# A change to a kernel

A Trainium2 kernel in raw Bass. Each change is traced through the code before it is run; then its result is given, and at the end why.

## The inputs

The reference program's inputs, by name, type and shape:

~~~text
x: float32 [64, 128, 128]
ctx_1024: float32 [64, 77, 128]
fside_BxSxS2_0: float32 [64, 128, 77]
mask_BxSxS2_ff0: float32 [64, 128, 77]
L0_attn_w_qkv: float32 [384, 128]
L0_attn_w_swiglu: float32 [256, 128]
L0_attn_w_out: float32 [128, 128]
L0_xattn_Wq: float32 [128, 128]
L0_xattn_bq: float32 [128]
L0_xattn_Wk: float32 [128, 128]
L0_xattn_bk: float32 [128]
L0_xattn_Wv: float32 [128, 128]
L0_xattn_bv: float32 [128]
L0_xattn_Wo: float32 [128, 128]
L0_xattn_bo: float32 [128]
L0_ffn_router_w: float32 [8, 128]
L0_ffn_expert_bias: float32 [8]
L0_ffn_w1: float32 [8, 256, 128]
L0_ffn_w3: float32 [8, 256, 128]
L0_ffn_w2: float32 [8, 128, 256]
L0_ffn_sw1: float32 [2, 256, 128]
L0_ffn_sw3: float32 [2, 256, 128]
L0_ffn_sw2: float32 [2, 128, 256]
L1_attn_W_in: float32 [128, 512]
L1_attn_b_in: float32 [512]
L1_attn_conv_w: float32 [256, 1, 4]
L1_attn_conv_b: float32 [256]
L1_attn_x_proj_w: float32 [256, 48]
L1_attn_dt_proj_w: float32 [16, 256]
L1_attn_dt_bias: float32 [256]
L1_attn_A_log: float32 [256, 16]
L1_attn_D_param: float32 [256]
L1_attn_W_out: float32 [256, 128]
L1_attn_b_out: float32 [128]
L1_xattn_Wq: float32 [128, 1024]
L1_xattn_bq: float32 [1024]
L1_xattn_Wk: float32 [128, 1024]
L1_xattn_bk: float32 [1024]
L1_xattn_Wv: float32 [128, 1024]
L1_xattn_bv: float32 [1024]
L1_xattn_Wo: float32 [1024, 128]
L1_xattn_bo: float32 [128]
L1_xattn_ln_gamma: float32 [128]
L1_xattn_ln_beta: float32 [128]
L1_ffn_w_gate: float32 [512, 128]
L1_ffn_w_up: float32 [512, 128]
L1_ffn_w_down: float32 [128, 512]
~~~

## The kernel

This version passes the check below. Parts that the changes do not touch are left out, as marked.

~~~python
from contextlib import ExitStack
import numpy as np
import concourse.bass as bass
from concourse import mybir
F32 = mybir.dt.float32
BF16 = mybir.dt.bfloat16
U32 = mybir.dt.uint32
ALU = mybir.AluOpType
ACT = mybir.ActivationFunctionType
AX = mybir.AxisListType
ds = bass.ds
B, T, D = 64, 128, 128
S2 = 77
GB = 4
NG = B // GB
# ... lines 16 to 28 left out
        self.sem = sem
        self.per_pass = per_pass
    def at(self, done, k):
        return done * self.per_pass + k
# ... lines 33 to 42 left out
    def sb(self, name, shape, dt=F32):
        return self.ctx.enter_context(self.nc.sbuf_tensor(name, shape, dt))
# ... lines 45 to 48 left out
    def lasting(self, name, per_pass):
        return Signal(self.ctx.enter_context(self.nc.semaphore(name)), per_pass)
    def sig(self, name, per_pass=1):
        self.own.append(Signal(self.own_ctx.enter_context(self.nc.semaphore(name)), per_pass))
        return self.own[-1]
# ... lines 54 to 115 left out
        def sb(name, shape, dt=F32):
            return ctx.enter_context(nc.sbuf_tensor(name, shape, dt))
# ... lines 118 to 120 left out
        def sig(name, per_pass=1):
            return core.sig(name, per_pass)
# ... lines 123 to 177 left out
        added = sig("a_added")
        measured = sig("a_measured")
# ... lines 180 to 469 left out
def phase_cross0(core):
# ... lines 471 to 475 left out
    with ExitStack() as ctx:
        def sb(name, shape, dt=F32):
            return ctx.enter_context(nc.sbuf_tensor(name, shape, dt))
        def ps(name, shape, dt=F32):
            return ctx.enter_context(nc.psum_tensor(name, shape, dt))
        core.next_signals()
        def sig(name, per_pass=1):
            return core.sig(name, per_pass)
# ... lines 484 to 503 left out
        y_ps = s_ps[:, quads - 1, 384:512]
        scores = s_ps[:, :, 0:per * S2].rearrange("p r (j s) -> p r j s", s=S2)
        prepared = sig("b_prepared", 2)
# ... lines 507 to 697 left out
        def _(pe):
# ... lines 699 to 734 left out
            def mix(i, s, j):
# ... lines 736 to 740 left out
                for r in range(quads):
                    cols = slice(32 * r, 32 * r + 32)
                    first = 32 * r + (128 - dk) * j
# ... lines 744 to 775 left out
def phase_moe(core):
    nc = core.nc
    with ExitStack() as ctx:
        table = [ctx.enter_context(nc.sbuf_tensor(f"m_table{n}", [128, TILES], U32)) for n in range(2)]
        core.y_dram = nc.dram_tensor("m_y_scratch", [2 * B * T, D], F32, kind="Internal").ap()
        route_and_share(core, table)
        run_experts(core, table, core.y_dram)
def route_and_share(core, table):
# ... lines 784 to 787 left out
    with ExitStack() as ctx:
        def sb(name, shape, dt=F32):
            return ctx.enter_context(nc.sbuf_tensor(name, shape, dt))
        def ps(name, shape, dt=F32):
            return ctx.enter_context(nc.psum_tensor(name, shape, dt))
        core.next_signals()
        def sig(name, per_pass=1):
            return core.sig(name, per_pass)
# ... lines 796 to 899 left out
        def _(act):
            def normalise(g):
# ... lines 902 to 904 left out
                for j in range(GB):
                    i = g * GB + j
                    last = nc.scalar.activation(xs[:, g % slots, 0, j, 0:D], x[:, i, :], ACT.Identity,
                                                bias=shift[:, i:i + 1], scale=core.rstd[:, i:i + 1])
# ... lines 909 to 1143 left out
def run_experts(core, table, y_dram):
    nc = core.nc
    halves = 2
    x_slots, w_slots, y_slots = 5, 3, 5
    with ExitStack() as ctx:
        def sb(name, shape, dt=F32):
            return ctx.enter_context(nc.sbuf_tensor(name, shape, dt))
        def ps(name, shape, dt=F32):
            return ctx.enter_context(nc.psum_tensor(name, shape, dt))
        core.next_signals()
        def sig(name, per_pass=1):
            return core.sig(name, per_pass)
# ... lines 1156 to 1170 left out
        up_ready = sig("e_up_ready", halves)
        silu_ready = sig("e_silu_ready", halves)
# ... lines 1173 to 1178 stand in the diff
            eng.wait_ge(slots[t % len(slots)].sem, slots[t % len(slots)].at(t // len(slots), 16))
        def all_scattered(eng, t):
# ... lines 1181 to 1183 left out
        def _(sp):
            for t in range(TILES):
                first = sp.value_load(table[0][0:1, t:t + 1], min_val=0, max_val=8 * REGION)
# ... lines 1187 to 1201 left out
            sp.wait_ge(core.landed["s"].sem, core.landed["s"].value)
            sp.wait_ge(core.landed["c"].sem, core.landed["c"].value)
# ... lines 1204 to 1216 left out
        def _(act):
            def copy_xT(t):
# ... lines 1219 to 1221 left out
                nc.scalar.activation(xT[:, t % 2, :], turn_ps[:, :], ACT.Copy).then_inc(xT_ready.sem, 1)
# ... lines 1223 to 1228 left out
            for t in range(TILES):
                if t + 1 < TILES:
# ... lines 1231 to 1236 stand in the diff
                landed(dve, x_in, t)
                if t >= y_slots:
# ... lines 1239 to 1252 left out
            for t in range(TILES):
                take_index(t)
                hidden(t, 0)
                if t >= 1:
# ... lines 1257 to 1262 stand in the diff
                landed(pe, x_in, t)
                if t >= 1:
                    pe.wait_ge(xT_ready.sem, xT_ready.at(t - 1, 1))
                for j in range(GB):
                    last = nc.tensor.transpose(turn_ps[:, j * 128:(j + 1) * 128], xg[:, t % x_slots, j, 0:D],
                                               core.ident[:, :])
# ... lines 1269 to 1297 left out
def phase_scan(core):
    nc = core.nc
    x = core.x
    halves, states, rank, taps = 2, 16, 16, 4
    deep = 4
# ... lines 1303 to 1315 left out
    with ExitStack() as ctx:
        def sb(name, shape, dt=F32):
            return ctx.enter_context(nc.sbuf_tensor(name, shape, dt))
        def ps(name, shape, dt=F32):
            return ctx.enter_context(nc.psum_tensor(name, shape, dt))
        core.next_signals()
# ... lines 1322 to 1332 stand in the diff
        conv = sb("s_conv", [128, halves, GB, T])
# ... lines 1334 to 1338 left out
        bc_rows = sb("s_bc_rows", [2 * states, GT])
# ... lines 1340 to 1345 left out
        read = sb("s_read", [128, deep, halves, GT])
        soft = conv_sig
        bc_dram = nc.dram_tensor("s_bc_scratch", [NG, 2 * states, GT], F32, kind="Internal").ap()
        decay = ps("s_decay_ps", [128, halves, GB, T])
        state = ps("s_state_ps", [128, halves, GT])
        y_ps = ps("s_y_ps", [128, halves, GT])
        f_ps = ps("s_f_ps", [128, 2, GT])
# ... lines 1353 to 1359 stand in the diff
        query_taken = sig("s_query_taken", 2)
        offset_ready = sig("s_offset_ready")
        offset_taken = sig("s_offset_taken")
        bias_ready = sig("s_bias_ready")
        bias_taken = sig("s_bias_taken")
# ... lines 1365 to 1369 left out
        combined = sig("s_combined", 3)
# ... lines 1371 to 1378 stand in the diff
        xT_ready = sig("s_xT_ready")
        z_ready = sig("s_z_ready", 4)
        z_copied = sig("s_z_copied", 4)
# ... lines 1382 to 1409 left out
        def ahead(g, n):
            return not isinstance(g, int) or g + n < NG
# ... lines 1412 to 1420 left out
        core.vp_dram = nc.dram_tensor("c_vp_scratch", [B * S2, 16 * 128], F32, kind="Internal").ap()
        lot_in = [sig(f"s_lot_in{n}", 16) for n in range(lot_slots)]
        core.lot_out = [sig(f"s_lot_out{n}", 16) for n in range(stages)]
# ... lines 1424 to 1444 left out
        fold_blocks = 8
        def head_rows(h):
            return slice(64 * (h % 2), 64 * (h % 2 + 1))
        def quad_of(w, k, m):
            return w[:, fold_blocks * m + 4 * k:fold_blocks * m + 4 * k + 4, :].rearrange("p h d -> p (h d)")
        block = ctx.enter_context(nc.Block())
# ... lines 1451 to 1466 stand in the diff
                             ).then_inc(bc_stored.sem, 16)
# ... lines 1468 to 1476 left out
            def load_c(g, c):
                slot = c_in[c % 2]
# ... lines 1479 to 1484 left out
                if c >= 2 or behind(g, 1):
                    sp.wait_ge(slot.sem, slot.at(g, 16 * (c // 2)))
                own = slice(states + per_chunk * c, states + per_chunk * (c + 1))
# ... lines 1488 to 1494 stand in the diff
            load_c(0, 0)
# ... lines 1496 to 1499 left out
            def load_lot(j):
                slot = lot_in[j % lot_slots]
                if j >= lot_slots:
                    sp.wait_ge(lot_made.sem, lot_made.at(parts * (j - lot_slots) + parts - 1, 1))
                    sp.wait_ge(slot.sem, slot.at(j // lot_slots, 0))
                sp.dma_start(lotT[:, j % lot_slots, 0:lot_width(j)],
                             core.ins["ctxT"].rearrange("p a s -> p (a s)")[:, 128 * j:128 * j + lot_width(j)]
                             ).then_inc(slot.sem, 16)
# ... lines 1508 to 1543 left out
        def _(pool):
# ... lines 1545 to 1548 left out
            nc.gpsimd.tensor_tensor(centre[:, :], centre[:, :], core.ident[:, :], ALU.add).then_inc(fold_laid.sem, 1)
# ... lines 1550 to 1555 left out
            nc.gpsimd.memset(xT[:, :, 0:taps - 1], 0.0).then_inc(cleared.sem, 1)
            nc.gpsimd.memset(dtT[:, :], 1.0).then_inc(cleared.sem, 1)
            def add_bo(g, s):
                pool.wait_ge(x_normed.sem, x_normed.at(g, 1))
                nc.gpsimd.tensor_tensor(x[:, ds(g * GB, GB), :], xs[:, :, :],
                                        core.w["s_bo"][:, :].unsqueeze(1).broadcast_to([128, GB, 128]),
# ... lines 1562 to 1572 stand in the diff
                if behind(g, 2):
# ... lines 1574 to 1593 left out
            def drive_state(g, s, n):
# ... lines 1595 to 1603 left out
                elif behind(g, 1):
                    pool.wait_ge(scanned.sem, scanned.at(g - 1, 2 * (states + n - drives + 1)))
# ... lines 1606 to 1608 left out
            def read_aside(g, n):
                k = aside.index(n)
                pool.wait_ge(scanned.sem, scanned.at(g, 2 * n + 2))
                slot = c_in[n // per_chunk % 2]
                pool.wait_ge(slot.sem, slot.at(g, 16 * (n // per_chunk // 2 + 1)))
                home = state_aside[:, (g * len(aside) + k) % 2, :, :]
                nc.gpsimd.tensor_tensor(home, home,
# ... lines 1616 to 1627 stand in the diff
                    if n == 7 and ahead(g, 1):
                        gate_res(g + 1, 1 - s)
                    if n == 12 and ahead(g, 1):
                        make_delta(g + 1, 1 - s)
                    if n == 13 and ahead(g, 1):
# ... lines 1633 to 1650 stand in the diff
                nc.scalar.activation(root[:, own], core.rstd[:, own], ACT.Sqrt).then_inc(rooted.sem, 1)
            def normalise(g, s):
                for n, batch in enumerate(batches):
# ... lines 1654 to 1658 left out
                for j in range(GB):
                    last = nc.scalar.activation(xs[:, j, :], x[:, g * GB + j, :], ACT.Identity,
                                                bias=shift[:, ds(g * GB + j, 1)],
                                                scale=core.rstd[:, ds(g * GB + j, 1)])
                last.then_inc(x_normed.sem, 1)
            def copy_xT(g, s):
                act.wait_ge(x_turned.sem, x_turned.at(g, 1))
                if isinstance(g, int) and g == 0:
# ... lines 1667 to 1669 left out
                nc.scalar.activation(xT[:, :, taps - 1:], f0_ps.rearrange("p (b t) -> p b t", t=T),
# ... lines 1671 to 1682 stand in the diff
                    act.wait_ge(res_ready.sem, res_ready.at(g, 0))
                nc.scalar.activation(res[:, m, :], f_ps[:, m, :], ACT.Identity,
                                     bias=core.w["s_b_in"][:, 2 + m:3 + m]).then_inc(z_copied.sem, 1)
            def tanh_conv(g, s):
                act.wait_ge(conv_fixed.sem, conv_fixed.at(g, 1))
                if behind(g, 1):
                    act.wait_ge(u_ready.sem, u_ready.at(g, 0))
                    act.wait_ge(delta_ready.sem, delta_ready.at(g, 0))
                nc.scalar.activation(conv_sig[:, :, :], conv[:, :, :, :].rearrange("p h b t -> p h (b t)"),
                                     ACT.Tanh, scale=0.5).then_inc(conv_th.sem, 1)
            def open_conv(g, s):
                act.wait_ge(conv_th.sem, conv_th.at(g, 1))
                nc.scalar.activation(conv_sig[:, :, :], conv_sig[:, :, :], ACT.Copy, scale=0.5,
                                     bias=0.5).then_inc(conv_gate.sem, 1)
            def tanh_res(g, s):
                act.wait_ge(z_copied.sem, z_copied.at(g, 4))
# ... lines 1699 to 1701 left out
            def open_res(g, s):
                act.wait_ge(res_th.sem, res_th.at(g, 1))
                nc.scalar.activation(res_gate[:, s, :, :], res_gate[:, s, :, :], ACT.Copy, scale=0.5,
                                     bias=0.5).then_inc(res_open.sem, 1)
            def copy_proj(g, s):
# ... lines 1707 to 1710 left out
                nc.scalar.activation(bc_rows[:, :], f0_ps[rows_bc, :], ACT.Copy).then_inc(proj_copied.sem, 1)
                nc.scalar.activation(dtT[0:rank, :], f0_ps[rows_dt, :], ACT.Copy).then_inc(proj_copied.sem, 1)
# ... lines 1713 to 1722 left out
            def soft_exp(g, s):
                act.wait_ge(raw_taken.sem, raw_taken.at(g, 1))
                nc.scalar.activation(soft[:, :, :], soft[:, :, :], ACT.Exp, scale=-1.0).then_inc(soft_steps.sem, 1)
            def soft_ln(g, s):
                act.wait_ge(soft_steps.sem, soft_steps.at(g, 1))
                nc.scalar.activation(soft[:, :, :], soft[:, :, :], ACT.Ln, bias=1.0).then_inc(soft_steps.sem, 1)
            def decay_state(g, s, n):
# ... lines 1730 to 1736 stand in the diff
                        act.wait_ge(scanned.sem, scanned.at(g, 2 * n - 1 + m))
                    elif behind(g, 1):
                        act.wait_ge(scanned.sem, scanned.at(g - 1, 2 * states - 1 + m))
                    nc.scalar.activation(
                        decay[:, m, :, 1:], delta[:, s, m, :].rearrange("p (b t) -> p b t", t=T)[:, :, 1:],
# ... lines 1742 to 1748 stand in the diff
                        tanh_res(g + 1, 1 - s)
                        open_res(g + 1, 1 - s)
                    if n == 2 and ahead(g, 2):
                        copy_xT(g + 2, s)
                    if n == 4 and ahead(g, 1):
                        copy_proj(g + 1, 1 - s)
                    if n == 6 and ahead(g, 1):
# ... lines 1756 to 1772 left out
            def take_lot(unit):
# ... lines 1774 to 1778 left out
                nc.scalar.activation(stage[0:lot_width(j), unit % stages, :], f_ps[0:lot_width(j), bank_of(unit), :],
                                     ACT.Copy).then_inc(lot_taken.sem, 1)
# ... lines 1781 to 1787 left out
            def take_keys(k):
                act.wait_ge(keys_ready.sem, keys_ready.at(0, k + 1))
                act.wait_ge(bias_ready.sem, bias_ready.at(0, 1))
                for m in range(2):
                    last = nc.scalar.activation(quad_of(wqk, k, m), state[:, m, :], ACT.Copy)
                last.then_inc(keys_taken.sem, 1)
            def take_values(k):
                act.wait_ge(values_ready.sem, values_ready.at(0, k + 1))
                act.wait_ge(offset_ready.sem, offset_ready.at(0, 1))
# ... lines 1797 to 1817 stand in the diff
            tanh_conv(0, 0)
            open_conv(0, 0)
            copy_res(0, 0, 0)
# ... lines 1821 to 1886 stand in the diff
                dve.wait_ge(folded.sem, folded.at(n, 1))
                nc.vector.scalar_tensor_tensor(gap[:, own], gap[:, own], D / 4.0, gap[:, own],
                                               ALU.mult, ALU.mult).then_inc(folded.sem, 1)
                dve.wait_ge(folded.sem, folded.at(n, 2))
                nc.vector.tensor_tensor(rstd, rstd, gap[:, own], ALU.add).then_inc(folded.sem, 1)
                dve.wait_ge(folded.sem, folded.at(n, 3))
                nc.vector.tensor_scalar(rstd, rstd, 1.0 / D, LN_EPS, ALU.mult, ALU.add).then_inc(folded.sem, 1)
                nc.vector.tensor_scalar(mean, mean, 0.5, None, ALU.mult)
            def refine(n):
                own = slice(batches[n].start * GB, batches[n].stop * GB)
                rstd = core.rstd[:, own]
                dve.wait_ge(rooted.sem, rooted.at(n, 1))
                nc.vector.reciprocal(root[:, own], root[:, own]).then_inc(folded.sem, 1)
                dve.wait_ge(folded.sem, folded.at(n, 5))
                nc.vector.tensor_tensor(gap[:, own], rstd, root[:, own], ALU.mult).then_inc(folded.sem, 1)
                dve.wait_ge(folded.sem, folded.at(n, 6))
                nc.vector.scalar_tensor_tensor(gap[:, own], gap[:, own], -0.5, root[:, own],
                                               ALU.mult, ALU.mult).then_inc(folded.sem, 1)
                dve.wait_ge(folded.sem, folded.at(n, 7))
                nc.vector.scalar_tensor_tensor(rstd, gap[:, own], 1.5, root[:, own],
                                               ALU.add, ALU.mult).then_inc(folded.sem, 1)
                dve.wait_ge(folded.sem, folded.at(n, 8))
                nc.vector.scalar_tensor_tensor(shift[:, own], core.mean[:, own], -1.0, rstd,
                                               ALU.mult, ALU.mult).then_inc(folded.sem, 1)
            combine(0)
            fold(0)
            combine(1)
# ... lines 1914 to 1927 stand in the diff
                    dve.wait_ge(keys_taken.sem, keys_taken.at(0, 2))
# ... lines 1929 to 1943 left out
            def read_state(g, s, n):
                dve.wait_ge(scanned.sem, scanned.at(g, 2 * n + 2))
                r = turn_of(g, n)
                if r >= deep:
                    dve.wait_ge(summed.sem, summed.at(0, r - deep + 1))
                if n % per_chunk == 0:
                    c = n // per_chunk
                    slot = c_in[c % 2]
                    dve.wait_ge(slot.sem, slot.at(g, 16 * (c // 2 + 1)))
# ... lines 1953 to 1962 left out
            def leave_group(g, s):
                dve.wait_ge(o_ready.sem, o_ready.at(g, 1))
                dve.wait_ge(bo_added.sem, bo_added.at(g, 1))
                here = x[:, ds(g * GB, GB), :].rearrange("p b d -> p (b d)")
                nc.vector.tensor_tensor(here, f1_ps, here, ALU.add).then_inc(x_steps.sem, 1)
            def body(g, s):
                for n in range(states):
# ... lines 1970 to 1975 stand in the diff
                        leave_group(g - 1, 1 - s)
# ... lines 1977 to 1980 left out
        def _(pe):
# ... lines 1982 to 1985 left out
            def bank_left(g, n, bank):
# ... lines 1987 to 1990 left out
                if bank == 0 and 8 <= n < 11 and ahead(g, 2):
                    pe.wait_ge(z_copied.sem, z_copied.at(g + 2, 1))
                if n >= 11 and ahead(g, 2):
                    pe.wait_ge(z_copied.sem, z_copied.at(g + 2, 3 + bank))
                if g == NG - 1 and bank == 1:
                    pe.wait_ge(x_steps.sem, x_steps.at(g - 1, 1))
            def make_lot(g, unit):
                j, part = unit // parts, unit % parts
                _, n, bank, _, _ = lot_at[unit]
                slot = lot_in[j % lot_slots]
                pe.wait_ge(slot.sem, slot.at(j // lot_slots, 16))
# ... lines 2002 to 2008 left out
            def turn(g, s):
                pe.wait_ge(x_normed.sem, x_normed.at(g, 1))
                lot_gone(g - 2, 0, 0)
                if behind(g, 1):
                    pe.wait_ge(z_copied.sem, z_copied.at(g - 1, 3))
                for j in range(GB):
                    last = nc.tensor.transpose(f0_ps[:, j * 128:(j + 1) * 128], xs[:, j, :], core.ident[:, :])
                last.then_inc(x_turned.sem, 1)
            def project_conv(g, s, m):
# ... lines 2018 to 2025 stand in the diff
                    last = nc.tensor.matmul(f_ps[:, m, :], tap_w[:, k, m * 128:(m + 1) * 128], xT[:, :, k:k + T],
                                            start=(k == 0), stop=(k == taps - 1))
                last.then_inc(z_ready.sem, 1)
            def project_res(g, s, m):
                if m == 0:
                    lot_gone(g - 2, 11, 0)
                pe.wait_ge(z_copied.sem, z_copied.at(g, m + 1))
                nc.tensor.matmul(f_ps[:, m, :], core.w["s_w_in"][:, 256 + m * 128:256 + (m + 1) * 128],
                                 xT[:, :, taps - 1:], start=True, stop=True).then_inc(z_ready.sem, 1)
            def project_bc(g, s):
# ... lines 2036 to 2039 left out
                else:
                    pe.wait_ge(z_copied.sem, z_copied.at(g, 3))
# ... lines 2042 to 2045 left out
            def project_dt(g, s):
# ... lines 2047 to 2051 left out
                if ahead(g, 1):
                    pe.wait_ge(z_copied.sem, z_copied.at(g, 4))
                for m in range(halves):
                    last = nc.tensor.matmul(f_ps[:, m, :], core.w["s_dt_proj"][:, m * 128:(m + 1) * 128],
                                            dtT[:, :], start=True, stop=True)
# ... lines 2057 to 2068 stand in the diff
                pe.wait_ge(read_out.sem, read_out.at(0, r + 1))
                for m in range(halves):
                    last = nc.tensor.matmul(y_ps[:, m, :], core.ident[:, :], read[:, r % deep, m, :],
# ... lines 2072 to 2080 left out
            def project_out(g, s):
                pe.wait_ge(y_ready.sem, y_ready.at(g, 1))
                if ahead(g, 2):
                    pe.wait_ge(z_copied.sem, z_copied.at(g + 2, 4))
# ... lines 2085 to 2134 left out
            def fold_bias():
                pe.wait_ge(query_taken.sem, query_taken.at(0, 2))
                for h in range(2 * fold_blocks):
                    b, rows = h // 2, head_rows(h)
                    last = nc.tensor.matmul(decay[:, h % 2, 1, b:b + 1], wqk[rows, b, :],
                                            core.w["c_bk"][rows, b:b + 1], start=True, stop=True)
                last.then_inc(bias_ready.sem, 1)
            def fold_keys(k):
                pe.wait_ge(query_taken.sem, query_taken.at(0, 2))
                if k >= 1:
                    pe.wait_ge(keys_taken.sem, keys_taken.at(0, k))
                for h in range(8 * k, 8 * k + 8):
                    b, rows = h // 2, head_rows(h)
                    last = nc.tensor.matmul(state[:, h % 2, 128 * (b % 4):128 * (b % 4 + 1)],
                                            wqk[rows, fold_blocks + b, :], wqk[rows, b, :], start=True, stop=True)
                last.then_inc(keys_ready.sem, 1)
            def fold_values(k):
                if k >= 1:
                    pe.wait_ge(values_taken.sem, values_taken.at(0, k))
                for h in range(8 * k, 8 * k + 8):
                    b, rows = h // 2, head_rows(h)
                    last = nc.tensor.matmul(y_ps[:, h % 2, 128 * (b % 4):128 * (b % 4 + 1)],
                                            wvo[rows, b, :], wvo[rows, fold_blocks + b, :], start=True, stop=True)
                last.then_inc(values_ready.sem, 1)
# ... lines 2159 to 2178 stand in the diff
            project_res(1, 1, 1)
            around(pe, body)
            project_out(NG - 1, 1)
def phase_cross1(core):
# ... lines 2183 to 2191 left out
    with ExitStack() as ctx:
        def sb(name, shape, dt=F32):
            return ctx.enter_context(nc.sbuf_tensor(name, shape, dt))
        def ps(name, shape, dt=F32):
            return ctx.enter_context(nc.psum_tensor(name, shape, dt))
        core.next_signals()
        def sig(name, per_pass=1):
            return core.sig(name, per_pass)
# ... lines 2200 to 2220 left out
        y_ps = turn_ps[:, 1, 0:128]
# ... lines 2222 to 2242 left out
        measured = sig("c_measured")
# ... lines 2244 to 2258 left out
        for i in range(-begin, B + 2):
            here = []
# ... lines 2261 to 2270 left out
        def _(sp):
# ... lines 2272 to 2279 left out
            def load_values(i):
# ... lines 2281 to 2283 left out
                slot = vp_in[i % vp_slots]
# ... lines 2285 to 2358 left out
        def _(act):
# ... lines 2360 to 2365 left out
            def take_key(u, n):
# ... lines 2367 to 2371 left out
                nc.scalar.activation(k[:, g % 2, h, :], f_ps[:, mine % 2, 0:GB * S2], ACT.Identity,
                                     bias=core.key_bias[:, h:h + 1]).then_inc(front_taken.sem, 1)
# ... lines 2374 to 2395 left out
            def step(i):
                early, middle, late = plan[i]
# ... lines 2398 to 2410 left out
        def _(dve):
# ... lines 2412 to 2463 left out
            def measure(i):
                dve.wait_ge(summed.sem, summed.at(i, 1))
                nc.vector.bn_stats(core.stats[:, i, :], x[:, i, :]).then_inc(measured.sem, 1)
# ... lines 2467 to 2493 left out
        def _(pe):
# ... lines 2495 to 2539 left out
            def mix(i):
                slot = vp_in[i % vp_slots]
# ... lines 2542 to 2547 left out
            def step(i):
                early, middle, late = plan[i]
# ... lines 2550 to 2562 left out
def phase_quantised(core):
# ... lines 2564 to 2571 left out
    with ExitStack() as ctx:
        def sb(name, shape, dt=F32):
            return ctx.enter_context(nc.sbuf_tensor(name, shape, dt))
        def ps(name, shape, dt=F32):
            return ctx.enter_context(nc.psum_tensor(name, shape, dt))
        core.next_signals()
        def sig(name, per_pass=1):
            return core.sig(name, per_pass)
# ... lines 2580 to 2601 left out
        stats = sb("q_stats", [128, GB, 6])
# ... lines 2603 to 2634 left out
        added = sig("q_added", 2)
# ... lines 2636 to 2772 left out
        def _(dve):
# ... lines 2774 to 2848 left out
            def leave(k, g, s):
# ... lines 2850 to 2852 left out
                for e in range(2):
                    here = x[:, ds(g * GB + 2 * s + e, 1), :].rearrange("p a d -> p (a d)")
# ... lines 2855 to 2937 left out
def build(nc, ins, out):
    with ExitStack() as ctx:
        core = Core(nc, ctx, ins, out)
        core.x = core.sb("x", [128, B, 128])
        core.stats = core.sb("stats", [128, B, 6])
        core.mean = core.sb("mean", [128, B])
        core.rstd = core.sb("rstd", [128, B])
        core.stat_gap = core.sb("stat_gap", [128, B])
        core.stat_root = core.sb("stat_root", [128, B])
        core.stat_turn = core.sb("stat_turn", [128, B])
        core.minus_half = core.sb("minus_half", [128, B])
        core.euler = core.sb("euler", [128, 32])
        core.ln_eps = core.sb("ln_eps", [128, 1])
# ... lines 2951 to 2956 stand in the diff
        core.filled = Landed(ctx.enter_context(nc.semaphore("filled")), FILLS)
        core.x_early = [Landed(ctx.enter_context(nc.semaphore(f"x_early{g}")), 1) for g in range(EARLY)]
        core.w = {}
        core.landed = {phase: Landed(ctx.enter_context(nc.semaphore(f"weights_{phase}")), len(names))
# ... lines 2961 to 2983 left out
        self.sem = sem
        self.value = 16 * count
# ... lines 2986 to 2995 left out
def layout(inputs):
# ... lines 2997 to 3011 left out
    return {
# ... lines 3013 to 3034 left out
        "s_taps": c(np.tile(i["L1_attn_conv_w"].reshape(256, 4).T.reshape(1, 4, 256), (128, 1, 1))),
# ... lines 3036 to 3076 left out
~~~

## The check

Each version is built for the chip and then run in the instruction-level simulator with its race detector on. The run must end, and the outputs must be finite and agree with the reference within bounds. A version can fail by a data race, a semaphore race, a deadlock, NaN or inf, wrong values, a read of memory that it has not written, or a refusal by the build. The simulator fills memory that was never written with NaN and refuses most reads of bytes that still belong to an earlier tile. The race detector takes semaphore waits and drains, with what follows from them, as order. Queue order serves between TensorE's matmuls and transposes, except in the row-tile case below; on another engine it does not order a compute instruction's write after an earlier compute instruction's read, whatever the distance. It also counts as data races, when nothing orders them, two engines on one PSUM bank and 32-partition quadrant, reads included; two matmuls from different row tiles of one tiling mode into one bank and quadrant; and two Pool instructions in which different Q7 cores both read or both write the same 16 partitions, the cores being counted from each operand's start partition. A wait on an engine's compute instruction covers its earlier compute instructions. Most reads of SBUF or PSUM bytes last written under another tensor's name are refused, padding included.

## Change 1, to the kernel above

~~~diff
--- before.py
+++ after.py
@@ -1173,6 +1173,8 @@
         h_ready = sig("e_h_ready", halves)
         downed = sig("e_downed")
         indexed = sig("e_indexed")
+        rates = sig("e_rates")
+        prepared = sig("e_prepared", 3)
         y_ready = sig("e_y_ready")
         scattered = [core.lasting(f"e_scattered{n}", 16 * GB) for n in range(y_slots)]
         def landed(eng, slots, t):
@@ -1231,6 +1233,8 @@
                     copy_xT(t + 1)
                 for n in range(halves):
                     open_gate(t, n)
+            act.wait_ge(core.landed["s"].sem, core.landed["s"].value)
+            nc.scalar.activation(core.decay_rate[:, :, :], core.w["s_A_log"][:, :, :], ACT.Exp).then_inc(rates.sem, 1)
         @block.vector
         def _(dve):
             def take_index(t):
@@ -1257,6 +1261,29 @@
                     weigh(t - 1)
                 hidden(t, 1)
             weigh(TILES - 1)
+            dve.wait_ge(core.landed["s"].sem, core.landed["s"].value)
+            nc.vector.tensor_tensor(
+                core.w["s_taps"][:, :, :], core.w["s_w_in"][:, 0:256].unsqueeze(1).broadcast_to([128, 4, 256]),
+                core.w["s_taps"][:, :, :], ALU.mult)
+            nc.vector.tensor_reduce(core.tap_sum[:, :], core.w["s_conv_w"][:, :, :], AX.X, ALU.add)
+            for t in range(3):
+                last = nc.vector.tensor_reduce(core.early[:, :, t:t + 1], core.w["s_conv_w"][:, :, 0:3 - t],
+                                               AX.X, ALU.add)
+            last.then_inc(prepared.sem, 1)
+            dve.wait_ge(prepared.sem, prepared.at(0, 1))
+            nc.vector.tensor_tensor(core.conv_bias[:, :], core.tap_sum[:, :], core.w["s_b_in"][:, 0:halves], ALU.mult)
+            nc.vector.tensor_tensor(core.early[:, :, :], core.early[:, :, :],
+                                    core.w["s_b_in"][:, 0:halves].unsqueeze(2).broadcast_to(
+                                        [128, halves, 3]), ALU.mult)
+            dve.wait_ge(prepared.sem, prepared.at(0, 2))
+            nc.vector.tensor_tensor(core.conv_bias[:, :], core.conv_bias[:, :], core.w["s_conv_b"][:, :],
+                                    ALU.add)
+            nc.vector.tensor_tensor(core.skip_w[:, :, :], core.ident[:, :].unsqueeze(1).broadcast_to([128, halves, 128]),
+                                    core.w["s_D"][:, :].unsqueeze(2).broadcast_to([128, halves, 128]),
+                                    ALU.mult)
+            dve.wait_ge(rates.sem, rates.at(0, 1))
+            nc.vector.tensor_scalar(core.neg_rate[:, :, :], core.decay_rate[:, :, :], -1.0, None,
+                                    ALU.mult)
         @block.tensor
         def _(pe):
             def turn_x(t):
@@ -1322,11 +1349,6 @@
         def sig(name, per_pass=1):
             return core.sig(name, per_pass)
         tap_w = core.w["s_taps"]
-        decay_rate = sb("s_decay_rate", [128, halves, states])
-        tap_sum = sb("s_tap_sum", [128, halves])
-        conv_bias = sb("s_conv_bias", [128, halves])
-        early = sb("s_early", [128, halves, taps - 1])
-        skip_w = sb("s_skip_w", [128, halves, 128])
         shift = sb("s_shift", [128, B])
         xs = sb("s_xs", [128, GB, 128])
         xT = sb("s_xT", [128, GB, taps - 1 + T])
@@ -1353,7 +1375,10 @@
         f0_ps, f1_ps = f_ps[:, 0, :], f_ps[:, 1, :]
         gap, root = core.stat_gap, core.stat_root
         batches = (range(0, 1), range(1, 3), range(3, NG))
-        y_in = [[sig(f"s_y_in{k}{n}", 16) for n in range(deep)] for k in range(2)]
+        added = (range(3, 6), range(6, 9), range(9, 12), range(12, NG))
+        y_in = [[sig(f"s_y_in{k}{n}", 16) for n in range(3)] for k in range(2)]
+        y_added = [[core.lasting(f"s_y_added{k}{n}", 16) for n in range(len(added))] for k in range(2)]
+        measured = sig("s_measured")
         fold_begun = sig("s_fold_begun", 4)
         fold_laid = sig("s_fold_laid", 4)
         query_centred = sig("s_query_centred", 2)
@@ -1371,8 +1396,6 @@
         folded = sig("s_first_folded", 9)
         rooted = sig("s_first_rooted")
         cleared = sig("s_cleared", 2)
-        rates = sig("s_rates")
-        prepared = sig("s_prepared", 6)
         x_normed = sig("s_x_normed")
         bo_added = sig("s_bo_added")
         x_turned = sig("s_x_turned")
@@ -1451,16 +1474,11 @@
         @block.sync
         def _(sp):
             def load_y(g):
-                if g >= deep:
-                    sp.wait_ge(combined.sem, combined.at(g - deep, 2))
                 for k in range(2):
-                    slot = y_in[k][g % deep]
-                    if g >= deep:
-                        sp.wait_ge(slot.sem, slot.at(g // deep, 0))
                     first = k * B * T + g * GT
-                    sp.dma_start(read[:, g % deep, k, :].rearrange("p (b d) -> p b d", b=GB),
+                    sp.dma_start(read[:, g, k, :].rearrange("p (b d) -> p b d", b=GB),
                                  core.y_dram[first:first + GT, :].rearrange("(b p) d -> p b d", b=GB)
-                                 ).then_inc(slot.sem, 16)
+                                 ).then_inc(y_in[k][g].sem, 16)
             def store_rows(g):
                 sp.wait_ge(proj_copied.sem, proj_copied.at(g, 1))
                 sp.dma_start(bc_dram[ds(g, 1), :, :].rearrange("a n t -> (a n) t"), bc_rows[:, :]
@@ -1488,7 +1506,7 @@
                 sp.dma_start(c_sb[:, c % 2, :, :].rearrange("p n t -> p (n t)"),
                              bc_dram[ds(g, 1), own, :].rearrange("a n t -> a (n t)").broadcast_to(
                                  [128, per_chunk * GT])).then_inc(slot.sem, 16)
-            for g in range(NG):
+            for g in range(added[0].start):
                 load_y(g)
             store_rows(0)
             load_b(0, 0)
@@ -1562,11 +1580,9 @@
                                         ALU.add).then_inc(bo_added.sem, 1)
             def fix_conv(g, s):
                 pool.wait_ge(z_copied.sem, z_copied.at(g, halves))
-                if isinstance(g, int) and g == 0:
-                    pool.wait_ge(prepared.sem, prepared.at(0, 4))
                 first = conv[:, :, :, 0:taps - 1]
                 nc.gpsimd.tensor_tensor(first, first,
-                                        early[:, :, :].unsqueeze(2).broadcast_to([128, halves, GB, taps - 1]),
+                                        core.early[:, :, :].unsqueeze(2).broadcast_to([128, halves, GB, taps - 1]),
                                         ALU.subtract).then_inc(conv_fixed.sem, 1)
             def gate_u(g, s):
                 pool.wait_ge(conv_gate.sem, conv_gate.at(g, 1))
@@ -1616,12 +1632,21 @@
                                         c_sb[:, n // per_chunk % 2, n % per_chunk, :].unsqueeze(1).broadcast_to(
                                             [128, halves, GT]),
                                         ALU.mult).then_inc(aside_read.sem, 1)
+            def add_experts(n, k):
+                if k:
+                    pool.wait_ge(y_added[0][n].sem, y_added[0][n].at(0, 16))
+                first, stop = added[n].start * GB, added[n].stop * GB
+                nc.gpsimd.dma_start(x[:, first:stop, :],
+                                    core.y_dram[k * B * T + first * T:k * B * T + stop * T, :].rearrange(
+                                        "(b p) d -> p b d", p=T), accum_op=ALU.add).then_inc(y_added[k][n].sem, 16)
             def body(g, s):
                 for n in range(states):
                     drive_state(g, s, n)
+                    if g == 0 and n == 0:
+                        fix_conv(1, 1)
                     if n - 2 in aside:
                         read_aside(g, n - 2)
-                    if n == 1 and ahead(g, 1):
+                    if n == (1 if g else 2) and ahead(g, 1):
                         gate_u(g + 1, 1 - s)
                     if n == 3 and ahead(g, 2):
                         add_bo(g + 2, s)
@@ -1633,18 +1658,22 @@
                         mult_du(g + 1, 1 - s)
                     if n == 14 and ahead(g, 2):
                         fix_conv(g + 2, s)
+            for n in range(len(added)):
+                add_experts(n, 0)
             add_bo(0, 0)
+            add_experts(0, 1)
+            add_experts(1, 1)
             fix_conv(0, 0)
             gate_u(0, 0)
             add_bo(1, 1)
             gate_res(0, 0)
+            add_experts(2, 1)
+            add_experts(3, 1)
             make_delta(0, 0)
             mult_du(0, 0)
-            fix_conv(1, 1)
             around(pool, body)
         @block.scalar
         def _(act):
-            nc.scalar.activation(decay_rate[:, :, :], core.w["s_A_log"][:, :, :], ACT.Exp).then_inc(rates.sem, 1)
             def take_root(n):
                 own = slice(batches[n].start * GB, batches[n].stop * GB)
                 act.wait_ge(folded.sem, folded.at(n, 4))
@@ -1671,12 +1700,10 @@
                                      ACT.Copy).then_inc(xT_ready.sem, 1)
             def copy_conv(g, s, m):
                 act.wait_ge(z_ready.sem, z_ready.at(g, m + 1))
-                if isinstance(g, int) and g == 0 and m == 0:
-                    act.wait_ge(prepared.sem, prepared.at(0, 4))
                 if m == 0 and behind(g, 1):
                     act.wait_ge(u_ready.sem, u_ready.at(g, 0))
                 nc.scalar.activation(conv[:, m, :, :].rearrange("p b t -> p (b t)"), f_ps[:, m, :], ACT.Identity,
-                                     bias=conv_bias[:, m:m + 1]).then_inc(z_copied.sem, 1)
+                                     bias=core.conv_bias[:, m:m + 1]).then_inc(z_copied.sem, 1)
             def copy_res(g, s, m):
                 act.wait_ge(z_ready.sem, z_ready.at(g, halves + m + 1))
                 if m == 0 and behind(g, 1):
@@ -1730,7 +1757,6 @@
                 if n == 0:
                     act.wait_ge(delta_ready.sem, delta_ready.at(g, 1))
                     if isinstance(g, int) and g == 0:
-                        act.wait_ge(prepared.sem, prepared.at(0, 6))
                         act.wait_ge(decay_cleared.sem, decay_cleared.at(0, 1))
                 for m in range(halves):
                     if n:
@@ -1742,7 +1768,13 @@
                         ACT.Exp, scale=core.neg_rate[:, m, n:n + 1]).then_inc(decay_ready.sem, 1)
             def body(g, s):
                 for n in range(states):
-                    decay_state(g, s, n)
+                    if g or n:
+                        decay_state(g, s, n)
+                    if g == 0 and n == 1:
+                        tanh_conv(1, 1)
+                        open_conv(1, 1)
+                    if g == 0 and n == 9:
+                        take_root(2)
                     for unit in taken_at(g, n, n + 1):
                         take_lot(unit)
                     if n == 5 and ahead(g, 1):
@@ -1797,21 +1829,20 @@
                 for m in range(2):
                     last = nc.scalar.activation(quad_of(wvo, k, m), y_ps[:, m, :], ACT.Copy)
                 last.then_inc(values_taken.sem, 1)
+            def take_bias():
+                act.wait_ge(bias_ready.sem, bias_ready.at(0, 1))
+                for m in range(2):
+                    last = nc.scalar.activation(core.key_bias[:, fold_blocks * m:fold_blocks * (m + 1)],
+                                                decay[:, m, 1, 0:fold_blocks], ACT.Copy)
+                last.then_inc(bias_taken.sem, 1)
             take_query(0)
             take_query(1)
             take_root(0)
             normalise(0, 0)
             act.wait_ge(offset_ready.sem, offset_ready.at(0, 1))
             nc.scalar.activation(core.w["c_bo"][:, :], f1_ps[:, 0:128], ACT.Copy).then_inc(offset_taken.sem, 1)
-            act.wait_ge(bias_ready.sem, bias_ready.at(0, 1))
-            for m in range(2):
-                last = nc.scalar.activation(core.key_bias[:, fold_blocks * m:fold_blocks * (m + 1)],
-                                            decay[:, m, 1, 0:fold_blocks], ACT.Copy)
-            last.then_inc(bias_taken.sem, 1)
             take_root(1)
             copy_xT(0, 0)
-            take_keys(0)
-            take_values(0)
             normalise(1, 1)
             copy_conv(0, 0, 0)
             copy_conv(0, 0, 1)
@@ -1821,66 +1852,52 @@
             copy_res(0, 0, 1)
             tanh_res(0, 0)
             open_res(0, 0)
-            take_keys(1)
             copy_xT(1, 1)
-            take_values(1)
+            take_bias()
             copy_proj(0, 0)
+            take_keys(0)
+            take_values(0)
             take_raw(0, 0)
             soft_exp(0, 0)
             soft_ln(0, 0)
             normalise(2, 0)
+            take_keys(1)
+            take_values(1)
+            decay_state(0, 0, 0)
             copy_conv(1, 1, 0)
             copy_conv(1, 1, 1)
             copy_res(1, 1, 0)
             copy_res(1, 1, 1)
-            tanh_conv(1, 1)
-            open_conv(1, 1)
-            take_root(2)
             around(act, body)
             for unit in taken_at(NG, 0, states):
                 take_lot(unit)
         @block.vector
         def _(dve):
-            nc.vector.tensor_tensor(
-                tap_w[:, :, :], core.w["s_w_in"][:, 0:256].unsqueeze(1).broadcast_to([128, taps, 256]),
-                tap_w[:, :, :], ALU.mult).then_inc(prepared.sem, 1)
-            nc.vector.tensor_reduce(tap_sum[:, :], core.w["s_conv_w"][:, :, :], AX.X, ALU.add)
-            for t in range(taps - 1):
-                last = nc.vector.tensor_reduce(early[:, :, t:t + 1], core.w["s_conv_w"][:, :, 0:taps - 1 - t],
-                                               AX.X, ALU.add)
-            last.then_inc(prepared.sem, 1)
-            dve.wait_ge(prepared.sem, prepared.at(0, 2))
-            nc.vector.tensor_tensor(conv_bias[:, :], tap_sum[:, :], core.w["s_b_in"][:, 0:halves], ALU.mult)
-            nc.vector.tensor_tensor(early[:, :, :], early[:, :, :],
-                                    core.w["s_b_in"][:, 0:halves].unsqueeze(2).broadcast_to(
-                                        [128, halves, taps - 1]), ALU.mult).then_inc(prepared.sem, 1)
-            dve.wait_ge(prepared.sem, prepared.at(0, 3))
-            nc.vector.tensor_tensor(conv_bias[:, :], conv_bias[:, :], core.w["s_conv_b"][:, :],
-                                    ALU.add).then_inc(prepared.sem, 1)
-            nc.vector.tensor_tensor(skip_w[:, :, :], core.ident[:, :].unsqueeze(1).broadcast_to([128, halves, 128]),
-                                    core.w["s_D"][:, :].unsqueeze(2).broadcast_to([128, halves, 128]),
-                                    ALU.mult).then_inc(prepared.sem, 1)
-            dve.wait_ge(rates.sem, rates.at(0, 1))
-            nc.vector.tensor_scalar(core.neg_rate[:, :, :], decay_rate[:, :, :], -1.0, None,
-                                    ALU.mult).then_inc(prepared.sem, 1)
             def combine(g):
                 here = x[:, g * GB:(g + 1) * GB, :].rearrange("p b d -> p (b d)")
                 for k in range(2):
-                    slot = y_in[k][g % deep]
-                    dve.wait_ge(slot.sem, slot.at(g // deep, 16))
+                    dve.wait_ge(y_in[k][g].sem, y_in[k][g].at(0, 16))
                     if k:
                         dve.wait_ge(combined.sem, combined.at(g, 1))
-                    nc.vector.tensor_tensor(here, here, read[:, g % deep, k, :], ALU.add).then_inc(combined.sem, 1)
+                    nc.vector.tensor_tensor(here, here, read[:, g, k, :], ALU.add).then_inc(combined.sem, 1)
                 dve.wait_ge(combined.sem, combined.at(g, 2))
                 for j in range(GB):
                     done = nc.vector.bn_stats(core.stats[:, g * GB + j, :], x[:, g * GB + j, :])
                 done.then_inc(combined.sem, 1)
+            def measure(n):
+                dve.wait_ge(y_added[1][n].sem, y_added[1][n].at(0, 16))
+                for i in range(added[n].start * GB, added[n].stop * GB):
+                    last = nc.vector.bn_stats(core.stats[:, i, :], x[:, i, :])
+                last.then_inc(measured.sem, 1)
             def fold(n):
                 own = slice(batches[n].start * GB, batches[n].stop * GB)
                 mean_even, spread_even = core.stats[:, own, 1], core.stats[:, own, 2]
                 mean_odd, spread_odd = core.stats[:, own, 4], core.stats[:, own, 5]
                 mean, rstd = core.mean[:, own], core.rstd[:, own]
-                dve.wait_ge(combined.sem, combined.at(batches[n].stop - 1, 3))
+                if n < 2:
+                    dve.wait_ge(combined.sem, combined.at(batches[n].stop - 1, 3))
+                else:
+                    dve.wait_ge(measured.sem, measured.at(len(added) - 1, 1))
                 nc.vector.tensor_tensor(gap[:, own], mean_even, mean_odd, ALU.subtract)
                 nc.vector.tensor_tensor(rstd, spread_even, spread_odd, ALU.add).then_inc(folded.sem, 1)
                 nc.vector.tensor_tensor(mean, mean_even, mean_odd, ALU.add)
@@ -1914,14 +1931,11 @@
             refine(0)
             combine(2)
             fold(1)
-            combine(3)
             refine(1)
+            measure(0)
             dve.wait_ge(bias_taken.sem, bias_taken.at(0, 1))
             nc.vector.memset(decay[:, :, :, 0:1], 0.0).then_inc(decay_cleared.sem, 1)
-            for g in range(4, NG):
-                combine(g)
-            fold(2)
-            refine(2)
+            measure(1)
             def scan_state(g, s, n):
                 dve.wait_ge(driven.sem, driven.at(g, n + 1))
                 if g == 0 and n == 0:
@@ -1970,6 +1984,12 @@
                     scan_state(g, s, n)
                     if n not in aside:
                         read_state(g, s, n)
+                    if g == 0 and n in (2, 4):
+                        measure(2 + (n - 2) // 2)
+                    if g == 0 and n == 6:
+                        fold(2)
+                    if g == 0 and n == 9:
+                        refine(2)
                     if n == 0 and behind(g, 1):
                         gate_y(g - 1, 1 - s)
                     if n == 3 and behind(g, 1):
@@ -2018,8 +2038,6 @@
                 lot_gone(g - 2, 8 + m, m)
                 if m == 0:
                     pe.wait_ge(xT_ready.sem, xT_ready.at(g, 1))
-                    if isinstance(g, int) and g == 0:
-                        pe.wait_ge(prepared.sem, prepared.at(0, 1))
                     if behind(g, 1):
                         pe.wait_ge(raw_taken.sem, raw_taken.at(g - 1, 2))
                 for k in range(taps):
@@ -2057,12 +2075,11 @@
                 last.then_inc(raw_ready.sem, 1)
             def skip(g, s):
                 if isinstance(g, int) and g == 0:
-                    pe.wait_ge(prepared.sem, prepared.at(0, 5))
                     pe.wait_ge(values_taken.sem, values_taken.at(0, 2))
                 if behind(g, 1):
                     pe.wait_ge(y_ready.sem, y_ready.at(g - 1, 1))
                 for m in range(halves):
-                    last = nc.tensor.matmul(y_ps[:, m, :], skip_w[:, m, :], u[:, s, m, :], start=True, stop=False)
+                    last = nc.tensor.matmul(y_ps[:, m, :], core.skip_w[:, m, :], u[:, s, m, :], start=True, stop=False)
                 last.then_inc(skipped.sem, 1)
             def sum_state(g, s, n):
                 r = turn_of(g, n)
@@ -2159,20 +2176,20 @@
             centre_query(0)
             centre_query(1)
             fold_offset()
-            fold_values(0)
-            fold_bias()
-            fold_keys(0)
             turn(0, 0)
             project_conv(0, 0, 0)
             pe.wait_ge(offset_taken.sem, offset_taken.at(0, 1))
             project_conv(0, 0, 1)
             project_res(0, 0, 0)
             project_res(0, 0, 1)
-            fold_keys(1)
+            fold_bias()
+            fold_keys(0)
+            fold_values(0)
             turn(1, 1)
-            fold_values(1)
             project_bc(0, 0)
             project_dt(0, 0)
+            fold_keys(1)
+            fold_values(1)
             project_conv(1, 1, 0)
             project_conv(1, 1, 1)
             project_res(1, 1, 0)
@@ -2951,6 +2968,11 @@
         core.neg_rate = core.sb("neg_rate", [128, 2, 16])
         core.rms_eps = core.sb("rms_eps", [128, 2 * GB])
         core.key_bias = core.sb("key_bias", [128, 16])
+        core.decay_rate = core.sb("s_decay_rate", [128, 2, 16])
+        core.tap_sum = core.sb("s_tap_sum", [128, 2])
+        core.conv_bias = core.sb("s_conv_bias", [128, 2])
+        core.early = core.sb("s_early", [128, 2, 3])
+        core.skip_w = core.sb("s_skip_w", [128, 2, 128])
         core.folded = ctx.enter_context(nc.semaphore("folded"))
         core.rooted = ctx.enter_context(nc.semaphore("rooted"))
         core.rows_dram = nc.dram_tensor("m_rows_scratch", [FILLS * 128 * FILL_ROWS, ROW], F32, kind="Internal").ap()
~~~

### Trace

Step 1, the hunks in order.
- run_experts signals: adds `rates` (1 per pass) and `prepared = sig("e_prepared", 3)`.
- run_experts ACT: after the tile loop, waits on `core.landed["s"]` and writes `core.decay_rate`, incrementing `rates`.
- run_experts DVE: after `weigh(TILES - 1)`, the tap product, `tap_sum`, `early`, `conv_bias`, `skip_w` and `neg_rate` are computed, with waits on `prepared` at 1 and 2 and on `rates` at 1.
- phase_scan buffers: five local tensors removed; `y_in` shrinks from 4 to 3 slots per k; `added`, 8 lasting `y_added` semaphores and `measured` are new; `rates` and `prepared` are removed.
- SP: `load_y` now serves groups 0 to 2 only, without reuse waits.
- Pool: `add_experts` issues accumulating DMAs into `x`; `fix_conv(1, 1)` moves into the body; one `gate_u` turn moves; the `prepared` wait goes.
- ACT: `prepared` waits go; `decay_state(0, 0, 0)`, `take_bias`, keys, values, conv gate and root 2 are reordered.
- DVE: the preparation leaves; `measure` replaces `combine` for groups 3 to 15; `fold(2)` and `refine(2)` move into the body.
- PE: `prepared` waits go and the fold matmuls are reordered.
- build: five `core` tensors, about 1.2 KB per partition.

Step 2, names and memory of the new core tensors. `core.decay_rate` is [128, 2, 16], 128 bytes; `tap_sum` 8; `conv_bias` 8; `early` 24; `skip_w` 1024. Their readers in the scan are `core.early`, `core.conv_bias`, `core.skip_w` and `core.neg_rate`. Each is written in run_experts under the same core name, so no renamed bytes are read. The growth outside the scan is about 1.2 KB; the totals of the other phases cannot be formed from the printed lines.

Step 3, the inputs of the new preparation. DVE waits `core.landed["s"].sem` to `core.landed["s"].value`, so `s_taps`, `s_w_in`, `s_conv_w`, `s_b_in`, `s_conv_b` and `s_D` have landed if they are among the "s" weights, as their names say. ACT waits on the same pair before reading `s_A_log`. `value = 16 * count` is the full count, which is what the Trainium skill's DMA page asks for. The operands are all SBUF; the broadcasts are step-0 reads, and DVE handles them.

Step 4, the semaphore count of the new preparation. Can each `prepared` wait be met? `at(done, k)` returns `done * per_pass + k`, so `prepared.at(0, 1)` is 1 and `prepared.at(0, 2)` is 2. DVE by hand:
- tap product: ends in `core.w["s_taps"][:, :, :], ALU.mult)`, no increment, value 0.
- `tap_sum` reduce: no increment, value 0.
- `early` reduces t = 0, 1, 2: only `last.then_inc(prepared.sem, 1)`, value 1.
- `dve.wait_ge(prepared.sem, prepared.at(0, 1))`: needs 1, met.
- `conv_bias` product: `... core.w["s_b_in"][:, 0:halves], ALU.mult)`, no increment, value 1.
- `early` product: ends `[128, halves, 3]), ALU.mult)`, no increment, value 1.
- `dve.wait_ge(prepared.sem, prepared.at(0, 2))`: needs 2, holds 1.

In the removed block the same `early` product ended in `.then_inc(prepared.sem, 1)` and brought the value to 3 for the wait on `at(0, 3)`. The moved block keeps the wait and loses that increment.

Step 5, could another increment supply the missing one? The signal `e_prepared` is created in this diff, so no unchanged line of run_experts, printed or left out, was written against it. The only other added code in run_experts is the ACT pair, and it increments `rates`. The other `prepared` signals, such as `b_prepared` in phase_cross0, are local variables of other functions with their own semaphores. Declaring 3 per pass adds nothing to the value; `per_pass` only multiplies `done`, which is 0 here. So the value stays at 1.

Could the wait be satisfied from an earlier use of the semaphore? `core.next_signals()` opens the phase and the sig is made after it; an old count would already break the wait on 1, and the passing code's signals all start from `at(0, ...)`. How the pooled signals are cleared stands in lines left out, but a wait on 2 with one increment is not rescued by any printed line.

Step 6, does the stop reach DVE at all? The wait stands after `weigh(TILES - 1)`, straight-line code executed once, with no condition. ACT's exp has no dependence on DVE beyond the tile loop, so `rates` reaches 1, but DVE sits at the earlier wait. DVE never issues the final `conv_bias` add, `skip_w` or `neg_rate`, and never leaves the block. The scan phase therefore does not start in any schedule.

Step 7, is there a race met earlier, in run_experts itself? The tap product reads and writes `s_taps` elementwise in one instruction. `tap_sum` and `early` are written and read by the next pair only after the wait on 1, which covers the earlier DVE instructions. The `conv_bias` product writes `conv_bias` for the first time. The `early` product works in place after that wait. The only cross-engine reader is ACT, which touches `s_A_log` and `decay_rate`; no other engine in the printed lines uses these bytes. No unordered pair appears before the stop.

Step 8, the scan, briefly, though it lies behind the stop. The first accumulating DMA of `added[n]` for k = 0 and the second for k = 1 are separated by `pool.wait_ge(y_added[0][n].sem, y_added[0][n].at(0, 16))`, so each read-modify-write sees the earlier one landed. The DMA page requires exactly this wait for accumulating DMAs on the same bytes, and Pool is the engine it names for them. `measure(n)` waits on `y_added[1][n]` at 16. With `read[:, g, k, :]` and g in 0 to 2, `deep = 4` leaves the index in bounds.

`fold(2)` waits `measured.at(3, 1)`, which is 4: `measure(0)` and `measure(1)` run in the prologue, `measure(2)` at n = 2, `measure(3)` at n = 4, and `fold(2)` at n = 6, so four increments precede it. This count agrees.

`take_root(2)` at ACT's n = 9 needs the fourth `folded` increment of batch 2 from DVE's n = 6, and `refine(2)` at DVE's n = 9 needs the root; DVE's `scan_state` through 9 needs `decay_ready` only through state 9, which ACT issues before `take_root(2)`. No cycle appears there.

The removed `prepared` waits on ACT, Pool and PE would have been covered by the phase boundary, had the preparation completed; the boundary's own lines are left out.

Step 9, weighing. One fault is certain on every schedule: DVE waits in run_experts for `prepared` to reach 2 while only one increment of it is issued anywhere. Space and semaphore totals could be a build refusal ahead of it, but the printed lines give no sum that exceeds a limit, and the growth is small. The forecast is a hang on that wait, before phase_scan begins.

Verdict before the run: it deadlocks (chance of passing: 2 in 100).

### Result

The version deadlocked.

~~~text
DeadlockException: Deadlock detected!
simulate(): machine quiescent with 8 timeline(s) still parked — deadlock:
  The program has branches, so an instruction said to be still to come may never run.
  Core 0: DVE is stuck at I-15502 (TensorTensor, kernel.py:1279): e_prepared (Sem209) is 1 and must be >= 2. Everything found on this core that adds to it has run; DVE I-15497 (TensorReduce, kernel.py:1270) is the last in program order.
  Core 0: PL is stuck at I-16531 (EventSemaphore, just before kernel.py:1563): barrier_Pool_Activation_PE_DVE_SP_gather (Sem96) is 3 and must be >= 4. DVE I-16526 (Drain, just before kernel.py:1882) would add 1, but comes 4 instructions after I-15502, where DVE is stuck; 12 more instructions would add to it.
  Core 0: PE is stuck at I-16525 (EventSemaphore, just before kernel.py:2142): barrier_Pool_Activation_PE_DVE_SP_release (Sem97) is 0 and must be >= 1. PL I-16532 (EventSemaphore, just before kernel.py:1563) would add 4, but comes 1 instruction after I-16531, where PL is stuck; 3 more instructions would add to it.
  Core 0: SP is stuck at I-16529 (EventSemaphore, just before kernel.py:1479): barrier_Pool_Activation_PE_DVE_SP_release (Sem97) is 0 and must be >= 1. PL I-16532 (EventSemaphore, just before kernel.py:1563) would add 4, but comes 1 instruction after I-16531, where PL is stuck; 3 more instructions would add to it.
  ... the rest
~~~

## Trying a fix

Step 4 found it: DVE I-15502 at kernel.py:1279 needs `e_prepared` (Sem209) at 2 and holds 1, last raised by I-15497 at line 1270. PE, SP and Pool only wait at the barrier; the rest is cut. The `early` product must again increment `prepared`.

~~~diff
--- before.py
+++ after.py
@@ -1275,5 +1275,5 @@
             nc.vector.tensor_tensor(core.early[:, :, :], core.early[:, :, :],
                                     core.w["s_b_in"][:, 0:halves].unsqueeze(2).broadcast_to(
-                                        [128, halves, 3]), ALU.mult)
+                                        [128, halves, 3]), ALU.mult).then_inc(prepared.sem, 1)
             dve.wait_ge(prepared.sem, prepared.at(0, 2))
             nc.vector.tensor_tensor(core.conv_bias[:, :], core.conv_bias[:, :], core.w["s_conv_b"][:, :],
~~~

The `early` product brings `prepared` to 2, and its completion covers the earlier `conv_bias` product, so the final add reads finished data. ACT raises `rates`, and DVE can reach the barrier. The declared 3 per pass stays above the two increments, harmless unless left-out lines use it. The scan, with its reordered folds and accumulating DMAs, now runs for the first time and is the main risk, though step 8 found no fault there. Chance of passing: 82 in 100.

The patched version passed the check.

The run confirms the single cause and shows no second fault behind it; the patched version was not run on a chip. The patch cures the fault: `prepared` really reaches 2, and the moved preparation stays whole, so nothing of the change is given up. The increment need not stand on the `early` product: on the `conv_bias` product it would also have met the wait and ordered the final add, which reads the result of that product. The scan hunks passed together; no run tested one alone.

## Why change 1 failed

The rule is arithmetic: a wait for at least 2 needs increments that add up to 2, here two of 1 each, and that do not themselves lie behind it. Before the change these lines were protected because the `early` product carried `.then_inc(prepared.sem, 1)`, the third increment there, ahead of the wait on `at(0, 3)`. The Trainium skill's page on debugging hangs names unsatisfiable semaphore waits as a cause, so a chip would hang as well.

The trace in hindsight. The forecast was right, and steps 4, 5 and 6 decided it; all three hold. Step 5 leaned on left-out lines for how signals are cleared, and the printed value of 1 settles that. Step 8 leaned on such lines for the phase boundary, and the parked barrier shows that one exists.

The doubt about space in steps 2 and 9 is settled too, since the program was built and reached the simulator.

To carry over. When a block of instructions moves to another phase with a new semaphore, walk the moved lines in order with the value written beside each, and check that every wait can still be met by increments, on its own engine or another, that do not themselves lie behind it.
